# Reordering TensorE and ScalarE work within each slot of the autocorrelation and FFN pipeline: interleaved weight-spectrum and transpose groups, row statistics, gate setup, and reuse of the V spectra

A Trainium2 kernel in raw Bass, reviewed for correctness before it was run.

## The reference

~~~python
import numpy as np
import jax
import jax.numpy as jnp
def _softmax(x, axis=-1):
    return jax.nn.softmax(x, axis=axis)
def _gelu(x):
    return jax.nn.gelu(x, approximate=True)
def _silu(x):
    return jax.nn.silu(x)
def _sigmoid(x):
    return jax.nn.sigmoid(x)
def _layernorm(x, axis=-1, eps=1e-05):
    m = jnp.mean(x, axis=axis, keepdims=True)
    v = jnp.var(x, axis=axis, keepdims=True)
    return (x - m) / jnp.sqrt(v + eps)
def _scatter_add(tgt, idx, src, axis=0):
    return tgt.at[idx].add(src)
def _segment_sum(src, seg, n):
    return jax.ops.segment_sum(src, seg, n)
kernel_name = 'mk_flamingo_gated_d1_seqx_r4_828ff6'
def setup_inputs(seed: int=0):
    np.random.seed(seed)
    _w = jnp.asarray
    def _rec_inputs():
        import jax
        import jax.numpy as jnp
        _rk = jax.random.key(seed)
        x = -0.000125 + 0.9999 * jax.random.normal(jax.random.fold_in(_rk, 1), (8, 256, 1024), jnp.float32)
        _lenS = 256 - jax.random.randint(jax.random.fold_in(_rk, 7), (8,), 0, max(1, 256 // 4) + 1, jnp.int32)
        _lenS2 = 256 - jax.random.randint(jax.random.fold_in(_rk, 8), (8,), 0, max(1, 256 // 4) + 1, jnp.int32)
        _ctx_4096P = jax.random.normal(jax.random.fold_in(_rk, 11), (8, 16, 1024), jnp.float32)
        _ctx_4096c = jax.random.dirichlet(jax.random.fold_in(_rk, 511), 0.3 * jnp.ones((16,), jnp.float32), (8, 256))
        _ctx_4096t = jnp.einsum('bsk,bkd->bsd', _ctx_4096c, _ctx_4096P)
        _ctx_4096t = _ctx_4096t * jax.lax.rsqrt(jnp.mean(jnp.square(_ctx_4096t)) + 1e-12) * 0.953939
        ctx_4096 = -1.52775e-05 + 0.999936 * (_ctx_4096t + 0.3 * jax.random.normal(jax.random.fold_in(_rk, 611), (8, 256, 1024), jnp.float32))
        _g = jax.random.normal(jax.random.fold_in(_rk, 9001), (2, 1), jnp.float32)
        _g = jnp.sign(_g) * jnp.maximum(jnp.abs(_g), 1.0) + (_g == 0) * 1.0
        g_xattn = _g[0]
        g_ffn = _g[1]
        return (x, ctx_4096, g_xattn, g_ffn)
    x, ctx_4096, g_xattn, g_ffn = _rec_inputs()
    def _L0_xattn_setup():
        import jax, jax.numpy as jnp
        import numpy as np
        H = 8
        C = 2
        def _autocorrelation(Q, K, V):
            B, L, D = Q.shape
            d = D // H
            q = Q.reshape(B, L, H, d).transpose(0, 2, 1, 3)
            k = K.reshape(B, L, H, d).transpose(0, 2, 1, 3)
            v = V.reshape(B, L, H, d).transpose(0, 2, 1, 3)
            qf = jnp.fft.fft(q, axis=2)
            kf = jnp.fft.fft(k, axis=2)
            corr = jnp.fft.ifft(qf * jnp.conj(kf), axis=2).real
            topk = int(C * np.log(L))
            w, idx = jax.lax.top_k(corr.transpose(0, 1, 3, 2), topk)
            w = jax.nn.softmax(w, axis=-1)
            pos = jnp.arange(L)[:, None]
            out = jnp.zeros_like(v)
            for i in range(topk):
                g = jnp.minimum(idx[:, :, None, :, i] + pos, L - 1)
                out = out + w[:, :, None, :, i] * jnp.take_along_axis(v, g, axis=2)
            return out.transpose(0, 2, 1, 3).reshape(B, L, D)
        key = jax.random.key(seed)
        k1, k2, k3 = jax.random.split(key, 3)
        B, L, D = (16, 128, 1024)
        Q = jax.random.normal(k1, (B, L, D), dtype=jnp.float32)
        K = jax.random.normal(k2, (B, L, D), dtype=jnp.float32)
        V = jax.random.normal(k3, (B, L, D), dtype=jnp.float32)
        return {'Q': Q, 'K': K, 'V': V}
    _L0_xattn_all = _L0_xattn_setup()
    _L0_xattn_in = {k: v for k, v in _L0_xattn_all.items() if k in ()}
    del _L0_xattn_all
    def _L0_ffn_setup():
        import jax, jax.numpy as jnp
        import numpy as np
        B_SZ, S, D_IN, D_OUT = (4, 1024, 1024, 1024)
        E, R = (16, 16)
        key = jax.random.key(seed)
        ks = jax.random.split(key, 6)
        x = jax.random.normal(ks[0], (B_SZ, S, D_IN), dtype=jnp.float32)
        W = jax.random.normal(ks[1], (D_OUT, D_IN), dtype=jnp.float32) * (1.0 / np.sqrt(D_IN))
        b = jax.random.normal(ks[2], (D_OUT,), dtype=jnp.float32) * 0.01
        A = jax.random.normal(ks[3], (E, R, D_IN), dtype=jnp.float32) * (1.0 / np.sqrt(D_IN))
        Bw = jax.random.normal(ks[4], (E, D_OUT, R), dtype=jnp.float32) * (1.0 / np.sqrt(R))
        probs = jax.random.uniform(ks[5], (E,), dtype=jnp.float32)
        probs = probs / jnp.sum(probs)
        return {'x': x, 'W': W, 'b': b, 'A': A, 'B': Bw, 'probs': probs}
    _L0_ffn_all = _L0_ffn_setup()
    _L0_ffn_in = {k: v for k, v in _L0_ffn_all.items() if k in ('W', 'b', 'A', 'B', 'probs')}
    del _L0_ffn_all
    return {'x': x, 'ctx_4096': ctx_4096, 'g_xattn': g_xattn, 'g_ffn': g_ffn, 'L0_ffn_W': _L0_ffn_in['W'], 'L0_ffn_b': _L0_ffn_in['b'], 'L0_ffn_A': _L0_ffn_in['A'], 'L0_ffn_B': _L0_ffn_in['B'], 'L0_ffn_probs': _L0_ffn_in['probs']}
def reference(x, ctx_4096, g_xattn, g_ffn, L0_ffn_W, L0_ffn_b, L0_ffn_A, L0_ffn_B, L0_ffn_probs):
    import jax
    import jax.numpy as jnp
    def _L0_xattn_ref(Q, K, V):
        import jax, jax.numpy as jnp
        import numpy as np
        H = 8
        C = 2
        def _autocorrelation(Q, K, V):
            B, L, D = Q.shape
            d = D // H
            q = Q.reshape(B, L, H, d).transpose(0, 2, 1, 3)
            k = K.reshape(B, L, H, d).transpose(0, 2, 1, 3)
            v = V.reshape(B, L, H, d).transpose(0, 2, 1, 3)
            qf = jnp.fft.fft(q, axis=2)
            kf = jnp.fft.fft(k, axis=2)
            corr = jnp.fft.ifft(qf * jnp.conj(kf), axis=2).real
            topk = int(C * np.log(L))
            w, idx = jax.lax.top_k(corr.transpose(0, 1, 3, 2), topk)
            w = jax.nn.softmax(w, axis=-1)
            pos = jnp.arange(L)[:, None]
            out = jnp.zeros_like(v)
            for i in range(topk):
                g = jnp.minimum(idx[:, :, None, :, i] + pos, L - 1)
                out = out + w[:, :, None, :, i] * jnp.take_along_axis(v, g, axis=2)
            return out.transpose(0, 2, 1, 3).reshape(B, L, D)
        return _autocorrelation(Q, K, V)
    def _L0_ffn_ref(x, W, b, A, B, probs):
        import jax, jax.numpy as jnp
        import numpy as np
        B_SZ, S, D_IN, D_OUT = (4, 1024, 1024, 1024)
        E, R = (16, 16)
        out = jnp.einsum('bsd,od->bso', x, W) + b
        h = jnp.einsum('bsd,erd->bser', x, A)
        contrib = jnp.einsum('bser,e,eor->bso', h, probs, B)
        return out + contrib
    x = x + jnp.tanh(g_xattn[0]) * _L0_xattn_ref(_layernorm(x, axis=-1), ctx_4096, ctx_4096)
    x = x + jnp.tanh(g_ffn[0]) * _L0_ffn_ref(_layernorm(x, axis=-1), L0_ffn_W, L0_ffn_b, L0_ffn_A, L0_ffn_B, L0_ffn_probs)
    return x
_drawn_inputs = setup_inputs
def setup_inputs(seed=0):
    import zlib
    import numpy as np
    out = dict(_drawn_inputs(seed))
    spreads = {}
    factors = {'L0_ffn_b': 8.0}
    for name, (base, spread) in spreads.items():
        noise = np.random.default_rng([zlib.crc32(name.encode()), seed]).standard_normal(out[name].shape)
        drawn = base * np.exp(spread * noise) if base else spread * noise
        out[name] = jnp.asarray(drawn.astype(out[name].dtype))
    for name, factor in factors.items():
        out[name] = (out[name] * factor).astype(out[name].dtype)
    return out
~~~

## The kernel before

This version passed the check below.

~~~python
from contextlib import ExitStack
import concourse.bass as bass
from concourse import mybir
F32 = mybir.dt.float32
F32R = mybir.dt.float32r
BF16 = mybir.dt.bfloat16
ALU = mybir.AluOpType
ACT = mybir.ActivationFunctionType
P = 128
BATCH, L, D = 8, 256, 1024
HALF = D // 2
UNITS = 2 * BATCH
TILES = HALF // P
KD = D // P
E, R = 16, 16
TOPK = 11
GONE = -3.0e38
EPS = 1e-5
FC, FS, NC, NS, IDENT = 0, P, 2 * P, 3 * P, 4 * P
MASK, NSIN = IDENT + P, IDENT + P + 1
CORR_C, CORR_S = NSIN + 1, NSIN + 1 + L
OUT = CORR_S + L
TABLE = OUT + 4 * L
T_FILLS = 6
XW_FILLS = 5
P1_STEPS = 4
P2_STEPS = 5
TOP_STEPS = 23
RS_STEPS = (5, 4)
FIX_STEPS = 4
RING = 4
PREPARED_PE = {(-1, "scores"): (0, 2), (-1, "end"): (2, 4), (0, "values"): (4, 8), (0, "scores"): (8, 10),
               (0, "end"): (10, 11), (1, "values"): (11, 16)}
PREPARED_ACT = {(-1, "scores"): (0, 2), (0, "softmax"): (2, 6), (0, "values"): (6, 7), (0, "scores"): (7, 9), (0, "end"): (9, 11),
                (1, "softmax"): (11, 16)}
PREPARED_DVE = {(-1, "end"): (0, 2), (0, "max"): (2, 3), (0, "replaced"): (3, 4), (0, "max again"): (4, 5),
                (0, "replaced again"): (5, 6), (0, "weights"): (6, 7), (0, "scores"): (7, 9), (0, "end"): (9, 11),
                (1, "max"): (11, 12), (1, "replaced"): (12, 13), (1, "max again"): (13, 14),
                (1, "replaced again"): (14, 16)}
def live(v, n):
    return not isinstance(v, int) or 0 <= v < n
def some(v):
    return not isinstance(v, int) or v > 0
def most(v, n):
    return min(v, n) if isinstance(v, int) else v
def blocks(prepared, slot, place):
    return range(*prepared.get((slot, place), (0, 0))) if isinstance(slot, int) else ()
def apart(eng, turns):
    eng.sem_inc(turns, 1)
def build(nc, x, ctx_kv, v_last, g_attn, g_ffn, W, bias, A, B, probs, table, out):
    with ExitStack() as ctx:
        def sb(name, shape, dt=F32):
            return ctx.enter_context(nc.sbuf_tensor(name, shape, dt))
        def sem(name):
            return ctx.enter_context(nc.semaphore(name))
        tab = sb("tab", [P, TABLE])
        w_hi = sb("w_hi", [P, KD, D], F32R)
        w_lo = sb("w_lo", [P, KD, D], F32R)
        xr = sb("xr", [P, RING, 2, D])
        qh = sb("qh", [P, 2, HALF])
        vt = sb("vt", [P, 2, D])
        vl = sb("vl", [P, D])
        eq, oq, ev, ov = (sb(n, [P, HALF]) for n in ("eq", "oq", "ev", "ov"))
        Q = sb("Q", [P, 2, HALF])
        Q_cross = sb("Q_cross", [P, 2, HALF])
        V = sb("V", [P, 2, 4, HALF])
        Wsp = sb("Wsp", [P, 4, HALF])
        W_cross = sb("W_cross", [P, 4, HALF])
        wfold = sb("wfold", [P, 2, HALF])
        corr = sb("corr", [P, TILES, L])
        left = sb("left", [P, TILES, L])
        prob = sb("prob", [P, TILES, L])
        top = sb("top", [P, TILES, 16])
        top_rel = sb("top_rel", [P, TILES, TOPK])
        top_exp = sb("top_exp", [P, TILES, TOPK])
        top_sum, log_sum, exp_bias = (sb(n, [P, TILES]) for n in ("top_sum", "log_sum", "exp_bias"))
        xhat = sb("xhat", [P, D])
        xT_hi = sb("xT_hi", [P, KD, P], F32R)
        xT_lo = sb("xT_lo", [P, KD, P], F32R)
        gbias = sb("gbias", [P, D])
        row_sum, row_sq, minus_mean = (sb(n, [P, 2]) for n in ("row_sum", "row_sq", "minus_mean"))
        stats, mv = sb("stats", [P, 2, 2, 6]), sb("mv", [P, 2, 2])
        var_eps = [sb(f"var_eps{n}", [P, 2]) for n in (1, 2)]
        rstd = [sb(f"rstd{n}", [P, 2]) for n in (1, 2)]
        shift = [sb(f"shift{n}", [P, 2]) for n in (1, 2)]
        consts = sb("consts", [P, 7, 2])
        g_in, g_t = sb("g_in", [P, 2]), sb("g_t", [P, 2])
        pr = sb("pr", [P, 2])
        t_ps, xw_ps, c_ps, fo_ps = (ctx.enter_context(nc.psum_tensor(n, [P, 2, 512], F32))
                                    for n in ("t_ps", "xw_ps", "c_ps", "fo_ps"))
        pB = xr[:, 3, :, :]
        A_sb = [xhat, gbias]
        spare = [xr[:, 2, :, :].rearrange("p r d -> p (r d)")
                 ] + [a[:, :, :].rearrange("p k n -> p (k n)") for a in (Wsp, W_cross)]
        W_rows = [spare[k // 2 % 3][:, k % 2 * D:(k % 2 + 1) * D] for k in range(KD)]
        ident = tab[:, IDENT:IDENT + P]
        mask = tab[:, MASK:MASK + 1]
        ld_tab, ld_x, ld_v, ld_vl, ld_g = (sem(n) for n in ("ld_tab", "ld_x", "ld_v", "ld_vl", "ld_g"))
        ld_B, ld_A, ld_probs, ld_bias = (sem(n) for n in ("ld_B", "ld_A", "ld_probs", "ld_bias"))
        ld_W = [sem(f"ld_W{k}") for k in range(KD)]
        ld_basis = sem("ld_basis")
        st_out = [sem("st_lo"), sem("st_hi")]
        g_ready, gbias_ready, basis_ready, consts_ready = (sem(n) for n in ("g_ready", "gbias_ready", "basis_ready",
                                                                           "consts_ready"))
        pB_done, prep_full, prep_sum, prep_hi, prep_lo = (sem(n) for n in ("pB_done", "prep_full", "prep_sum",
                                                                          "prep_hi", "prep_lo"))
        xw_full, xw_evac, t_full, t_evac = (sem(n) for n in ("xw_full", "xw_evac", "t_full", "t_evac"))
        ft_full, ft_hi, ft_lo, f_full, f_evac = (sem(n) for n in ("ft_full", "ft_hi", "ft_lo", "f_full", "f_evac"))
        o_full, x1_step, c_full, c_evac = (sem(n) for n in ("o_full", "x1_step", "c_full", "c_evac"))
        top_step, top_act, exp_done = (sem(n) for n in ("top_step", "top_act", "exp_done"))
        p1_step, p2_step, nyq1, nyq2, fix_step = (sem(n) for n in ("p1_step", "p2_step", "nyq1", "nyq2", "fix_step"))
        sum_done, sq_done, stats_done, mv_done = (sem(n) for n in ("sum_done", "sq_done", "stats_done", "mv_done"))
        rs_step = [sem("rs1_step"), sem("rs2_step")]
        qhat_done, q_fold, kv_fold, xhat_done, gb_added = (sem(n) for n in ("qhat_done", "q_fold", "kv_fold",
                                                                           "xhat_done", "gb_added"))
        act_turns, dve_turns, sp_turns = (sem(n) for n in ("act_turns", "dve_turns", "sp_turns"))
        block = ctx.enter_context(nc.Block())
        def x_tile(b, r):
            return xr[:, b & (RING - 1), r, :]
        def x_half(b, r, h):
            return xr[:, b & (RING - 1), r, h * HALF:(h + 1) * HALF]
        def all_slots(eng, slot):
            for i in (-1, 0, 1):
                slot(i, 0)
                slot(i, 1)
            with eng.Fori(2, 7) as i:
                slot(i, 0)
                slot(i, 1)
            for i in (7, 8, 9):
                slot(i, 0)
                slot(i, 1)
        @block.sync
        def _(sp):
            sp.dma_start(xr[:, 0, :, :], x[0]).then_inc(ld_x, 16)
            sp.dma_start(tab[:, 0:CORR_C], table[:, 0:CORR_C]).then_inc(ld_tab, 16)
            sp.dma_start(vt[:, :, :], ctx_kv[0]).then_inc(ld_v, 16)
            sp.dma_start(g_in[:, 0:1], g_attn.partition_broadcast(P)).then_inc(ld_g, 16)
            sp.dma_start(g_in[:, 1:2], g_ffn.partition_broadcast(P)).then_inc(ld_g, 16)
            sp.dma_start(vl[:, :], v_last[0].partition_broadcast(P)).then_inc(ld_vl, 16)
            for q in range(2):
                sp.dma_start(pr[:, q:q + 1],
                             probs[q * 8:(q + 1) * 8].unsqueeze(1).broadcast_to((8, R)).unsqueeze(2)
                             ).then_inc(ld_probs, 16)
            sp.dma_start(pB, B.rearrange("(a p) o -> p a o", p=P)).then_inc(ld_B, 16)
            for q in range(2):
                sp.dma_start(A_sb[q][:, :], A.rearrange("e r d -> (e r) d")[q * P:(q + 1) * P]).then_inc(ld_A, 16)
            sp.dma_start(tab[:, CORR_C:TABLE], table[:, CORR_C:TABLE]).then_inc(ld_basis, 16)
            for k in range(6):
                sp.dma_start(W_rows[k], W[k * P:(k + 1) * P]).then_inc(ld_W[k], 16)
            sp.wait_ge(ld_x, 16)
            sp.dma_start(xr[:, 1, :, :], x[1]).then_inc(ld_x, 16)
            sp.wait_ge(kv_fold, 4)
            sp.wait_ge(ld_v, 16)
            sp.dma_start(vt[:, :, :], ctx_kv[1]).then_inc(ld_v, 16)
            for k in (6, 7):
                sp.wait_ge(prep_lo, 2 * (k - 5))
                sp.dma_start(W_rows[k], W[k * P:(k + 1) * P]).then_inc(ld_W[k], 16)
            def body(i):
                if live(i - 2, BATCH):
                    sp.wait_ge(f_evac, 2 * (i - 2) + 2)
                    apart(sp, sp_turns)
                    sp.dma_start(out[i - 2, 1], x_tile(i - 2, 1)).then_inc(st_out[1], 16)
                if live(i + 1, BATCH):
                    sp.wait_ge(fix_step, FIX_STEPS * (2 * i + 2))
                    sp.wait_ge(ld_vl, 16 * (i + 1))
                    sp.dma_start(vl[:, :], v_last[i + 1].partition_broadcast(P)).then_inc(ld_vl, 16)
                if live(i - 1, BATCH):
                    sp.wait_ge(f_evac, 2 * (i - 1) + 1)
                    apart(sp, sp_turns)
                    sp.dma_start(out[i - 1, 0], x_tile(i - 1, 0)).then_inc(st_out[0], 16)
                if live(i + 2, BATCH):
                    sp.wait_ge(kv_fold, 4 * (i + 2))
                    apart(sp, sp_turns)
                    sp.wait_ge(ld_v, 16 * (i + 2))
                    sp.dma_start(vt[:, :, :], ctx_kv[i + 2]).then_inc(ld_v, 16)
                    if not isinstance(i, int) or i >= 2:
                        for r in range(2):
                            sp.wait_ge(st_out[r], 16 * (i - 1))
                    else:
                        sp.wait_ge(prep_lo, 2 * KD)
                    sp.wait_ge(ld_x, 16 * (i + 2))
                    apart(sp, sp_turns)
                    sp.dma_start(xr[:, (i + 2) & (RING - 1), :, :], x[i + 2]).then_inc(ld_x, 16)
            body(0)
            sp.dma_start(gbias[:, :], bias.partition_broadcast(P)).then_inc(ld_bias, 16)
            body(1)
            with sp.Fori(2, 6) as i:
                body(i)
            for i in (6, 7, 8, 9):
                body(i)
            for r in range(2):
                sp.wait_ge(st_out[r], 16 * BATCH)
        @block.tensor
        def _(pe):
            mm = nc.tensor.matmul
            pe.wait_ge(ld_tab, 16)
            def prepare_weights(u, place):
                for n in blocks(PREPARED_PE, u, place):
                    k, q = n // 2, n % 2
                    cols = slice(q * HALF, (q + 1) * HALF)
                    if n == 0:
                        pe.wait_ge(ld_A, 32)
                        pe.wait_ge(pB_done, 2)
                    if n >= 2:
                        pe.wait_ge(prep_sum, n - 1)
                    for a in range(2):
                        last = mm(fo_ps[:, q, :], A_sb[a][:, k * P:(k + 1) * P], pB[:, a, cols],
                                  start=(a == 0), stop=(a == 1))
                    last.then_inc(prep_full, 1)
            def transform(v, fills):
                for k in fills:
                    c, src = ((FC, eq), (FS, oq), (FC, ev), (FS, ov), (NC, ov), (NS, ev))[k]
                    if k >= 2 or some(v):
                        pe.wait_ge(t_evac, T_FILLS * v + k - 1)
                    mm(t_ps[:, k % 2, :], tab[:, c:c + P], src[:, :], start=True, stop=True).then_inc(t_full, 1)
            def slot(i, s):
                u = 2 * i + s
                v = u - 1
                if live(v, UNITS):
                    pe.wait_ge(top_step, TOP_STEPS * (v + 1))
                    if some(v):
                        pe.wait_ge(xw_evac, XW_FILLS * v)
                    for f in range(2):
                        for t in range(TILES):
                            last = nc.tensor.transpose(xw_ps[:, f, t * P:(t + 1) * P],
                                                       prob[:, t, f * P:(f + 1) * P], ident)
                    last.then_inc(xw_full, 1)
                j = u - 3
                if live(u + 1, UNITS):
                    if some(j) and live(j, UNITS):
                        pe.wait_ge(ft_lo, j)
                    pe.wait_ge(q_fold, 2 * (u + 2))
                    transform(u + 1, (0, 1))
                if live(v, UNITS):
                    for k, (c, f) in enumerate(((FC, 0), (FS, 1), (NC, 1), (NS, 0))):
                        pe.wait_ge(xw_evac, XW_FILLS * v + max(k, 1))
                        mm(xw_ps[:, k % 2, :], tab[:, c:c + P], wfold[:, f, :],
                           start=True, stop=True).then_inc(xw_full, 1)
                if live(j, UNITS):
                    pe.wait_ge(xhat_done, j + 1)
                    pe.wait_ge(t_evac, most(T_FILLS * (u + 1) + 2, T_FILLS * UNITS))
                    if some(j):
                        pe.wait_ge(ft_lo, j)
                    for f in range(2):
                        for k in range(4):
                            last = nc.tensor.transpose(t_ps[:, f, k * P:(k + 1) * P],
                                                       xhat[:, (4 * f + k) * P:(4 * f + k + 1) * P], ident)
                        last.then_inc(ft_full, 1)
                    pe.wait_ge(x1_step, most(u - 1, UNITS))
                    if some(j):
                        pe.wait_ge(f_evac, j)
                    for k in range(KD):
                        if k % 4 == 0:
                            pe.wait_ge(ft_hi, 2 * j + k // 4 + 1)
                        for wt in (w_hi, w_lo):
                            for q in range(2):
                                mm(fo_ps[:, q, :], xT_hi[:, k, :], wt[:, k, q * HALF:(q + 1) * HALF],
                                   start=(k == 0 and wt is w_hi), stop=False)
                    pe.wait_ge(ft_lo, j + 1)
                    for q in range(2):
                        for k in range(KD):
                            last = mm(fo_ps[:, q, :], xT_lo[:, k, :], w_hi[:, k, q * HALF:(q + 1) * HALF],
                                      start=False, stop=(k == KD - 1))
                    last.then_inc(f_full, 1)
                prepare_weights(u, "values")
                v = u + 1
                if live(v, UNITS):
                    pe.wait_ge(kv_fold, 2 * (v + 1))
                    if live(j, UNITS):
                        pe.wait_ge(ft_lo, j + 1)
                    transform(v, (2, 3, 4, 5))
                v = u - 1
                if live(v, UNITS):
                    pe.wait_ge(p2_step, P2_STEPS * (v + 1))
                    pe.wait_ge(nyq2, v + 1)
                    if some(v):
                        pe.wait_ge(x1_step, v)
                    else:
                        pe.wait_ge(basis_ready, 1)
                        pe.wait_ge(prep_sum, 2 * KD)
                    if live(j, UNITS):
                        pe.wait_ge(f_evac, j + 1)
                    for r in range(2):
                        for k, spec in enumerate((Wsp[:, 0, :], W_cross[:, 0, :], Wsp[:, 2, :], W_cross[:, 2, :])):
                            c = OUT + k * L + r * P
                            last = mm(fo_ps[:, r, :], tab[:, c:c + P], spec, start=(k == 0), stop=(k == 3))
                    last.then_inc(o_full, 1)
                prepare_weights(u, "scores")
                v = u + 1
                if live(v, UNITS):
                    if isinstance(u, int) and u == -1:
                        pe.wait_ge(ld_basis, 16)
                    pe.wait_ge(p1_step, P1_STEPS * (v + 1))
                    pe.wait_ge(nyq1, v + 1)
                    if some(v):
                        pe.wait_ge(c_evac, 2 * v)
                    for n in range(2):
                        for t in (2 * n, 2 * n + 1):
                            ps = c_ps[:, n, (t % 2) * L:(t % 2 + 1) * L]
                            mm(ps, Q[:, 0, t * P:(t + 1) * P], tab[:, CORR_C:CORR_C + L], start=True, stop=False)
                            last = mm(ps, Q_cross[:, 0, t * P:(t + 1) * P], tab[:, CORR_S:CORR_S + L],
                                      start=False, stop=True)
                        last.then_inc(c_full, 1)
                prepare_weights(u, "end")
            all_slots(pe, slot)
        @block.scalar
        def _(act):
            def prepare_weights(u, place):
                for n in blocks(PREPARED_ACT, u, place):
                    k, q = n // 2, n % 2
                    cols = slice(q * HALF, (q + 1) * HALF)
                    act.wait_ge(prep_sum, n + 1)
                    nc.scalar.activation(w_hi[:, k, cols], W_rows[k][:, cols], ACT.Copy, scale=g_t[:, 1:2]
                                         ).then_inc(prep_hi, 1)
            def gates():
                act.wait_ge(ld_g, 32)
                nc.scalar.activation(g_t[:, :], g_in[:, :], ACT.Tanh).then_inc(g_ready, 1)
                act.preload_act_table_set("natural_log_exp_and_others")
            def gated_basis():
                act.wait_ge(g_ready, 1)
                act.wait_ge(ld_basis, 16)
                nc.scalar.activation(tab[:, OUT:OUT + 4 * L], tab[:, OUT:OUT + 4 * L], ACT.Copy,
                                     scale=g_t[:, 0:1]).then_inc(basis_ready, 1)
            def normalize(r, b, j):
                act.wait_ge(rs_step[1], RS_STEPS[1] * (b + 1))
                if some(j):
                    act.wait_ge(ft_full, 2 * j)
                apart(act, act_turns)
                nc.scalar.activation(xhat[:, :], x_tile(b, r), ACT.Identity, bias=shift[1][:, r:r + 1],
                                     scale=rstd[1][:, r:r + 1]).then_inc(xhat_done, 1)
            def copy_spectra(v, fills, h):
                for k in fills:
                    act.wait_ge(t_full, T_FILLS * v + k + 1)
                    if k == 0 and some(v):
                        act.wait_ge(c_full, 2 * v)
                    if k == 2 and some(v - 1):
                        act.wait_ge(p2_step, P2_STEPS * (v - 1))
                    dst = Q[:, k, :] if k < 2 else V[:, h, k - 2, :]
                    nc.scalar.activation(dst, t_ps[:, k % 2, :], ACT.Copy).then_inc(t_evac, 1)
            def slot(i, s):
                u = 2 * i + s
                v = u - 1
                if live(v, UNITS):
                    act.wait_ge(xw_full, XW_FILLS * v + 1)
                    nc.scalar.activation(wfold[:, :, :], xw_ps[:, :, :], ACT.Copy).then_inc(xw_evac, 1)
                if live(u + 1, UNITS):
                    copy_spectra(u + 1, (0, 1), 1 - s)
                if s == 1 and live(i - 1, BATCH):
                    normalize(0, i - 1, 2 * (i - 1))
                if live(v, UNITS):
                    for k in range(4):
                        act.wait_ge(xw_full, XW_FILLS * v + k + 2)
                        if k == 0 and some(v):
                            act.wait_ge(o_full, v)
                        elif k == 0:
                            act.wait_ge(prep_lo, 8)
                        nc.scalar.activation(Wsp[:, k, :], xw_ps[:, k % 2, :], ACT.Copy).then_inc(xw_evac, 1)
                j = u - 3
                if live(j, UNITS):
                    for f in range(2):
                        act.wait_ge(ft_full, 2 * j + f + 1)
                        nc.scalar.activation(xT_hi[:, 4 * f:4 * f + 4, :],
                                             t_ps[:, f, :].rearrange("p (k n) -> p k n", k=4),
                                             ACT.Copy).then_inc(ft_hi, 1)
                prepare_weights(u, "softmax")
                if live(u, UNITS):
                    act.wait_ge(top_step, TOP_STEPS * u + 13)
                    nc.scalar.activation(top_exp[:, :, :], top_rel[:, :, :], ACT.Exp).then_inc(top_act, 1)
                    act.wait_ge(top_step, TOP_STEPS * u + 19)
                    nc.scalar.activation(log_sum[:, :], top_sum[:, :], ACT.Ln).then_inc(top_act, 1)
                    act.wait_ge(top_step, TOP_STEPS * u + 20)
                    for t in range(TILES):
                        nc.scalar.activation(prob[:, t, :], corr[:, t, :], ACT.Exp,
                                             bias=exp_bias[:, t:t + 1]).then_inc(exp_done, 1)
                if s == 0 and live(i + 1, BATCH):
                    scrap = qh[:, :, :].bitcast(BF16)
                    act.wait_ge(ld_x, 16 * (i + 2))
                    if some(i + 1):
                        act.wait_ge(q_fold, 4 * (i + 1))
                        act.wait_ge(rs_step[0], RS_STEPS[0] * (i + 1))
                    apart(act, act_turns)
                    for r in range(2):
                        nc.scalar.activation(scrap[:, r, :], x_tile(i + 1, r), ACT.Identity,
                                             accum_out=row_sum[:, r:r + 1]).then_inc(sum_done, 1)
                    act.wait_ge(rs_step[0], RS_STEPS[0] * (i + 1) + 1)
                    apart(act, act_turns)
                    for r in range(2):
                        nc.scalar.activation(scrap[:, r, :], x_tile(i + 1, r), ACT.Square,
                                             bias=minus_mean[:, r:r + 1],
                                             accum_out=row_sq[:, r:r + 1]).then_inc(sq_done, 1)
                prepare_weights(u, "values")
                v = u + 1
                if live(v, UNITS):
                    copy_spectra(v, (2, 3, 4, 5), 1 - s)
                if isinstance(u, int) and u == -1:
                    gated_basis()
                w = u + 2
                if live(w, UNITS):
                    act.wait_ge(rs_step[0], RS_STEPS[0] * (i + 2))
                    if some(w):
                        act.wait_ge(q_fold, 2 * w)
                    apart(act, act_turns)
                    for r in range(2):
                        nc.scalar.activation(qh[:, r, :], x_half(i + 1, r, s), ACT.Identity,
                                             bias=shift[0][:, r:r + 1],
                                             scale=rstd[0][:, r:r + 1]).then_inc(qhat_done, 1)
                prepare_weights(u, "scores")
                v = u + 1
                if live(v, UNITS):
                    for n in range(2):
                        act.wait_ge(c_full, 2 * v + n + 1)
                        nc.scalar.activation(corr[:, 2 * n:2 * n + 2, :],
                                             c_ps[:, n, :].rearrange("p (t l) -> p t l", t=2),
                                             ACT.Copy).then_inc(c_evac, 1)
                prepare_weights(u, "end")
                if s == 1 and live(i - 1, BATCH):
                    normalize(1, i - 1, 2 * (i - 1) + 1)
            gates()
            all_slots(act, slot)
        @block.vector
        def _(dve):
            tt = nc.vector.tensor_tensor
            stt = nc.vector.scalar_tensor_tensor
            def expert_weights():
                dve.wait_ge(ld_probs, 32)
                dve.wait_ge(ld_B, 16)
                for a in range(2):
                    tt(pB[:, a, :], pB[:, a, :], pr[:, a:a + 1].broadcast_to((P, D)), ALU.mult
                       ).then_inc(pB_done, 1)
            def prepare_weights(u, place):
                for n in blocks(PREPARED_DVE, u, place):
                    k, q = n // 2, n % 2
                    rows = W_rows[k][:, q * HALF:(q + 1) * HALF]
                    dve.wait_ge(ld_W[k], 16)
                    dve.wait_ge(prep_full, n + 1)
                    tt(rows, fo_ps[:, q, :], rows, ALU.add).then_inc(prep_sum, 1)
                    for m in ([n - 1] if n >= 1 else []) + ([n] if n == 2 * KD - 1 else []):
                        k, q = m // 2, m % 2
                        cols = slice(q * HALF, (q + 1) * HALF)
                        dve.wait_ge(prep_hi, m + 1)
                        stt(out=w_lo[:, k, cols], in0=W_rows[k][:, cols], scalar=g_t[:, 1:2],
                            in1=w_hi[:, k, cols].bitcast(F32), op0=ALU.mult, op1=ALU.subtract).then_inc(prep_lo, 1)
            def layer_stats(b, h):
                if h == 0 and some(b):
                    dve.wait_ge(mv_done, 2 * b)
                apart(dve, dve_turns)
                for r in range(2):
                    nc.vector.bn_stats(stats[:, r, h, :], x_half(b, r, h)).then_inc(stats_done, 1)
                if h == 1:
                    if some(b):
                        dve.wait_ge(rs_step[1], RS_STEPS[1] * b)
                    dve.wait_ge(stats_done, 4 * (b + 1))
                    apart(dve, dve_turns)
                    for r in range(2):
                        nc.vector.bn_aggr(mv[:, r, :], stats[:, r, :, :]).then_inc(mv_done, 1)
            def slot(i, s):
                u = 2 * i + s
                base = TOP_STEPS * u
                if live(u, UNITS):
                    dve.wait_ge(c_evac, 2 * (u + 1))
                    apart(dve, dve_turns)
                    for t in range(TILES):
                        nc.vector.max(top[:, t, 0:8], corr[:, t, :]).then_inc(top_step, 1)
                    prepare_weights(u, "max")
                    dve.wait_ge(top_step, base + 4)
                    apart(dve, dve_turns)
                    for t in range(TILES):
                        nc.vector.match_replace(left[:, t, :], top[:, t, 0:8], corr[:, t, :], GONE
                                                ).then_inc(top_step, 1)
                    prepare_weights(u, "replaced")
                    dve.wait_ge(top_step, base + 8)
                    apart(dve, dve_turns)
                    for t in range(TILES):
                        nc.vector.max(top[:, t, 8:16], left[:, t, :]).then_inc(top_step, 1)
                    prepare_weights(u, "max again")
                    dve.wait_ge(top_step, base + 12)
                    tt(top_rel[:, :, :], top[:, :, 0:TOPK], top[:, :, 0:1].broadcast_to((P, TILES, TOPK)),
                       ALU.subtract).then_inc(top_step, 1)
                    nc.vector.memset(top[:, :, TOPK:16], GONE).then_inc(top_step, 1)
                    dve.wait_ge(top_step, base + 14)
                    apart(dve, dve_turns)
                    for t in range(TILES):
                        nc.vector.match_replace(left[:, t, :], top[:, t, 8:16], left[:, t, :], GONE
                                                ).then_inc(top_step, 1)
                    prepare_weights(u, "replaced again")
                j = u - 3
                if live(j, UNITS):
                    dve.wait_ge(ft_hi, 2 * j + 2)
                    tt(xT_lo[:, :, :].rearrange("p k n -> p (k n)"), t_ps[:, :, :].rearrange("p f n -> p (f n)"),
                       xT_hi[:, :, :].rearrange("p k n -> p (k n)").bitcast(F32), ALU.subtract).then_inc(ft_lo, 1)
                if live(u, UNITS):
                    dve.wait_ge(top_act, 2 * u + 1)
                    nc.vector.reduce_sum(top_sum[:, :], top_exp[:, :, :], mybir.AxisListType.X
                                         ).then_inc(top_step, 1)
                v = u - 1
                p2 = P2_STEPS * v
                h = 1 - s
                if live(v, UNITS):
                    def pairs(a):
                        return a.rearrange("p (g c) n -> p g c n", g=2)
                    dve.wait_ge(xw_evac, XW_FILLS * (v + 1))
                    dve.wait_ge(fix_step, FIX_STEPS * (v + 1))
                    if some(v):
                        dve.wait_ge(o_full, v)
                    else:
                        dve.wait_ge(prep_lo, 12)
                    tt(pairs(W_cross[:, :, :]), pairs(V[:, h, :, :]), pairs(Wsp[:, :, :])[:, :, ::-1, :],
                       ALU.mult).then_inc(p2_step, 1)
                if live(u, UNITS):
                    dve.wait_ge(top_act, 2 * u + 2)
                    stt(out=exp_bias[:, :], in0=log_sum[:, :], scalar=-1.0, in1=top[:, :, 0],
                        op0=ALU.mult, op1=ALU.subtract).then_inc(top_step, 1)
                if live(v, UNITS):
                    dve.wait_ge(p2_step, p2 + 1)
                    tt(Wsp[:, :, :], V[:, h, :, :], Wsp[:, :, :], ALU.mult).then_inc(p2_step, 1)
                    tt(W_cross[:, 0::2, :], W_cross[:, 0::2, :], W_cross[:, 1::2, :], ALU.subtract
                       ).then_inc(p2_step, 1)
                    dve.wait_ge(p2_step, p2 + 2)
                    stt(out=Wsp[:, 0, :], in0=Wsp[:, 1, :], scalar=mask, in1=Wsp[:, 0, :], op0=ALU.mult,
                        op1=ALU.add).then_inc(p2_step, 1)
                    tt(Wsp[:, 2, :], Wsp[:, 2, :], Wsp[:, 3, :], ALU.add).then_inc(p2_step, 1)
                if live(u, UNITS):
                    dve.wait_ge(exp_done, TILES * (u + 1))
                    stt(out=left[:, :, :], in0=left[:, :, :], scalar=0.95 * GONE, in1=prob[:, :, :],
                        op0=ALU.is_le, op1=ALU.mult).then_inc(top_step, 1)
                    dve.wait_ge(top_step, base + 21)
                    for f, op in enumerate((ALU.add, ALU.subtract)):
                        tt(prob[:, :, f * P:(f + 1) * P], left[:, :, 0:P], left[:, :, L - 1:P - 1:-1],
                           op).then_inc(top_step, 1)
                prepare_weights(u, "weights")
                if live(j, UNITS):
                    b, r = (i - 2, 1) if s == 0 else (i - 1, 0)
                    dve.wait_ge(gb_added, j + 1)
                    dve.wait_ge(f_full, j + 1)
                    tt(x_tile(b, r), x_tile(b, r), fo_ps[:, :, :].rearrange("p q n -> p (q n)"), ALU.add
                       ).then_inc(f_evac, 1)
                v = u + 1
                if live(v, UNITS):
                    p1 = P1_STEPS * v
                    K = V[:, h, 0:2, :]
                    if isinstance(u, int) and u == -1:
                        dve.wait_ge(ld_tab, 16)
                    dve.wait_ge(t_evac, T_FILLS * v + 4)
                    if some(v):
                        dve.wait_ge(c_full, 2 * v)
                    tt(Q_cross[:, :, :], Q[:, :, :], K[:, ::-1, :], ALU.mult).then_inc(p1_step, 1)
                    dve.wait_ge(p1_step, p1 + 1)
                    tt(Q[:, :, :], Q[:, :, :], K, ALU.mult).then_inc(p1_step, 1)
                    tt(Q_cross[:, 0, :], Q_cross[:, 0, :], Q_cross[:, 1, :], ALU.subtract).then_inc(p1_step, 1)
                    dve.wait_ge(p1_step, p1 + 2)
                    stt(out=Q[:, 0, :], in0=Q[:, 1, :], scalar=mask, in1=Q[:, 0, :], op0=ALU.mult, op1=ALU.add
                        ).then_inc(p1_step, 1)
                prepare_weights(u, "scores")
                w = u + 2
                if live(w, UNITS):
                    if some(w):
                        dve.wait_ge(t_full, T_FILLS * w)
                    dve.wait_ge(ld_v, 16 * (i + 2))
                    kv = [vt[:, r, s * HALF:(s + 1) * HALF] for r in range(2)]
                    tt(ev[:, :], kv[0], kv[1], ALU.add).then_inc(kv_fold, 1)
                    tt(ov[:, :], kv[0], kv[1], ALU.subtract).then_inc(kv_fold, 1)
                if isinstance(u, int) and u == -2:
                    expert_weights()
                prepare_weights(u, "end")
                v = u - 1
                if live(v, UNITS):
                    b = i - 1 if s == 0 else i
                    dve.wait_ge(o_full, v + 1)
                    rows = xr[:, b & (RING - 1), :, h * HALF:(h + 1) * HALF]
                    tt(rows, rows, fo_ps[:, :, :], ALU.add).then_inc(x1_step, 1)
                    dve.wait_ge(x1_step, v + 1)
                    layer_stats(b, h)
            all_slots(dve, slot)
        @block.gpsimd
        def _(pool):
            ptt = nc.gpsimd.tensor_tensor
            for c, value in enumerate((-0.5, EPS, -1.0, float(L), 1.0 / D, -1.0 / D, 1.0)):
                nc.gpsimd.memset(consts[:, c, :], value).then_inc(consts_ready, 1)
            pool.wait_ge(consts_ready, 7)
            one_row = consts[0:1, 6, 0:1].broadcast_to((1, HALF))
            minus_half, eps, minus_one, steps, one_dth, minus_dth = (consts[:, c, :] for c in range(6))
            def query_scales(b):
                step, done = rs_step[0], RS_STEPS[0] * b
                pool.wait_ge(sum_done, 2 * (b + 1))
                ptt(minus_mean[:, :], row_sum[:, :], minus_dth, ALU.mult).then_inc(step, 1)
                pool.wait_ge(sq_done, 2 * (b + 1))
                ptt(var_eps[0][:, :], row_sq[:, :], one_dth, ALU.mult).then_inc(step, 1)
                pool.wait_ge(step, done + 2)
                ptt(var_eps[0][:, :], var_eps[0][:, :], eps, ALU.add).then_inc(step, 1)
                pool.wait_ge(step, done + 3)
                ptt(rstd[0][:, :], var_eps[0][:, :], minus_half, ALU.pow).then_inc(step, 1)
                pool.wait_ge(step, done + 4)
                ptt(shift[0][:, :], minus_mean[:, :], rstd[0][:, :], ALU.mult).then_inc(step, 1)
            def row_scales(b):
                step, done = rs_step[1], RS_STEPS[1] * b
                pool.wait_ge(mv_done, 2 * (b + 1))
                ptt(var_eps[1][:, :], mv[:, :, 1], eps, ALU.add).then_inc(step, 1)
                pool.wait_ge(step, done + 1)
                ptt(rstd[1][:, :], var_eps[1][:, :], minus_half, ALU.pow).then_inc(step, 1)
                pool.wait_ge(step, done + 2)
                ptt(shift[1][:, :], mv[:, :, 0], rstd[1][:, :], ALU.mult).then_inc(step, 1)
                pool.wait_ge(step, done + 3)
                ptt(shift[1][:, :], shift[1][:, :], minus_one, ALU.mult).then_inc(step, 1)
            def gated_bias(b, r, j):
                pool.wait_ge(xhat_done, j + 1)
                ptt(x_tile(b, r), x_tile(b, r), gbias[:, :], ALU.add).then_inc(gb_added, 1)
            def slot(i, s):
                u = 2 * i + s
                if s == 1 and live(i - 1, BATCH):
                    if isinstance(i, int) and i == 1:
                        pool.wait_ge(ld_bias, 16)
                        pool.wait_ge(g_ready, 1)
                        ptt(gbias[:, :], gbias[:, :], g_t[:, 1:2].broadcast_to((P, D)), ALU.mult
                            ).then_inc(gbias_ready, 1)
                        pool.wait_ge(gbias_ready, 1)
                    gated_bias(i - 1, 0, 2 * (i - 1))
                v = u - 1
                if live(v, UNITS):
                    pool.wait_ge(p2_step, P2_STEPS * (v + 1))
                    ptt(W_cross[0:1, 0, :], Wsp[0:1, 1, :], one_row, ALU.mult).then_inc(nyq2, 1)
                if s == 0 and live(i + 1, BATCH):
                    if some(i + 1):
                        pool.wait_ge(qhat_done, 4 * (i + 1))
                    query_scales(i + 1)
                v = u + 1
                if live(v, UNITS):
                    pool.wait_ge(p1_step, P1_STEPS * (v + 1))
                    ptt(Q_cross[0:1, 0, :], Q[0:1, 1, :], one_row, ALU.mult).then_inc(nyq1, 1)
                w = u + 2
                if live(w, UNITS):
                    if some(w):
                        pool.wait_ge(t_full, T_FILLS * (w - 1) + 2)
                    pool.wait_ge(qhat_done, 2 * (w + 1))
                    ptt(eq[:, :], qh[:, 0, :], qh[:, 1, :], ALU.add).then_inc(q_fold, 1)
                    ptt(oq[:, :], qh[:, 0, :], qh[:, 1, :], ALU.subtract).then_inc(q_fold, 1)
                if s == 0 and live(i - 1, BATCH):
                    if some(i - 1):
                        pool.wait_ge(xhat_done, 2 * (i - 1))
                    row_scales(i - 1)
                v = u + 1
                if live(v, UNITS):
                    h = 1 - s
                    b = i if s == 0 else i + 1
                    cols = slice(h * HALF, (h + 1) * HALF)
                    fix = FIX_STEPS * v
                    pool.wait_ge(ld_vl, 16 * (b + 1))
                    ptt(vl[0:1, cols], vl[0:1, cols], steps[0:1, 0:1].broadcast_to((1, HALF)), ALU.mult
                        ).then_inc(fix_step, 1)
                    pool.wait_ge(fix_step, fix + 1)
                    ptt(V[0:1, h, 0, :], V[0:1, h, 0, :], vl[0:1, cols], ALU.add).then_inc(fix_step, 1)
                    pool.wait_ge(fix_step, fix + 2)
                    ptt(vl[:, cols], vl[:, cols], tab[:, NSIN:NSIN + 1].broadcast_to((P, HALF)), ALU.mult
                        ).then_inc(fix_step, 1)
                    pool.wait_ge(fix_step, fix + 3)
                    pool.wait_ge(t_evac, T_FILLS * (v + 1))
                    ptt(V[:, h, 3, :], V[:, h, 3, :], vl[:, cols], ALU.add).then_inc(fix_step, 1)
                if s == 1 and live(i - 1, BATCH):
                    gated_bias(i - 1, 1, 2 * (i - 1) + 1)
            all_slots(pool, slot)
def constants():
    import numpy as np
    f = np.arange(P)
    n = f + 0.5
    sine_f = f.copy()
    sine_f[0] = P
    odd = (2 * f + 1) * np.pi / L
    t = np.arange(L)
    rows = np.concatenate([t[:P], t[:P - 1:-1]])
    cos, sin = 2 * np.cos(2 * np.pi * np.outer(f, t) / L), -2 * np.sin(2 * np.pi * np.outer(f, t) / L)
    cos[0], sin[0] = 1.0, (-1.0) ** t
    scale = 1.0 / L
    parts = [
        np.cos(2 * np.pi * np.outer(n, f) / L), np.sin(2 * np.pi * np.outer(n, sine_f) / L),
        np.cos(np.outer(n, odd)), np.sin(np.outer(n, odd)),
        np.eye(P), (f > 0)[:, None], (-1.0 / np.sin(odd / 2) / np.where(f == 0, L, 1))[:, None],
        cos * scale, sin * scale,
        cos[:, rows] * scale / 2, sin[:, rows] * scale / 2,
        np.cos(np.outer(odd, rows)) * scale, -np.sin(np.outer(odd, rows)) * scale,
    ]
    return np.ascontiguousarray(np.concatenate(parts, axis=1).astype(np.float32))
def kernel(**inputs):
    import numpy as np
    import concourse.bacc as bacc
    from concourse.bass_utils import run_bass_kernel_spmd
    def paired(a):
        return np.ascontiguousarray(np.stack([a[:, :P], a[:, :P - 1:-1]], axis=2))
    data = {k: np.asarray(v) for k, v in inputs.items()}
    arrays = {
        "x": paired(data["x"]), "ctx": paired(data["ctx_4096"]),
        "v_last": np.ascontiguousarray(data["ctx_4096"][:, L - 1, :]),
        "g_xattn": data["g_xattn"], "g_ffn": data["g_ffn"], "W": data["L0_ffn_W"].T, "b": data["L0_ffn_b"],
        "A": data["L0_ffn_A"],
        "B": data["L0_ffn_B"].transpose(0, 2, 1).reshape(E * R, D), "probs": data["L0_ffn_probs"], "table": constants(),
    }
    arrays = {f"in_{k}": np.ascontiguousarray(v) for k, v in arrays.items()}
    nc = bacc.Bacc("TRN2", target_bir_lowering=False, num_devices=1)
    args = [nc.dram_tensor(k, v.shape, mybir.dt.from_np(v.dtype), kind="ExternalInput").ap()
            for k, v in arrays.items()]
    out = nc.dram_tensor("out", (BATCH, 2, P, D), F32, kind="ExternalOutput").ap()
    build(nc, *args, out)
    r = run_bass_kernel_spmd(nc, [arrays], core_ids=[0])
    got = r.results[0]["out"]
    return np.concatenate([got[:, 0], got[:, 1, ::-1]], axis=1)
~~~

## The change

The change shortens stalls between TensorE and ScalarE without altering the arithmetic. The four weight-spectrum matmuls and two transpose groups of a slot alternate on TensorE, and ScalarE drains them in the same order. The first normalization of a batch moves ahead of the query-spectrum copies, the next batch's row statistics move after the V-spectrum copies while the pipeline fills, and the tanh gates move off the head of the ScalarE queue. ScalarE also starts overwriting a V half once both multiplies that read it have finished, instead of waiting for the whole product sequence.

~~~diff
--- before.py
+++ after.py
@@ -230,23 +230,25 @@
                     if some(j) and live(j, UNITS):
                         pe.wait_ge(ft_lo, j)
                     pe.wait_ge(q_fold, 2 * (u + 2))
                     transform(u + 1, (0, 1))
-                if live(v, UNITS):
-                    for k, (c, f) in enumerate(((FC, 0), (FS, 1), (NC, 1), (NS, 0))):
-                        pe.wait_ge(xw_evac, XW_FILLS * v + max(k, 1))
-                        mm(xw_ps[:, k % 2, :], tab[:, c:c + P], wfold[:, f, :],
-                           start=True, stop=True).then_inc(xw_full, 1)
-                if live(j, UNITS):
-                    pe.wait_ge(xhat_done, j + 1)
-                    pe.wait_ge(t_evac, most(T_FILLS * (u + 1) + 2, T_FILLS * UNITS))
-                    if some(j):
-                        pe.wait_ge(ft_lo, j)
-                    for f in range(2):
+                for f in range(2):
+                    if live(v, UNITS):
+                        for k, (c, fold) in list(enumerate(((FC, 0), (FS, 1), (NC, 1), (NS, 0))))[2 * f:2 * f + 2]:
+                            pe.wait_ge(xw_evac, XW_FILLS * v + max(k, 1))
+                            mm(xw_ps[:, k % 2, :], tab[:, c:c + P], wfold[:, fold, :],
+                               start=True, stop=True).then_inc(xw_full, 1)
+                    if live(j, UNITS):
+                        if f == 0:
+                            pe.wait_ge(xhat_done, j + 1)
+                            pe.wait_ge(t_evac, most(T_FILLS * (u + 1) + 2, T_FILLS * UNITS))
+                            if some(j):
+                                pe.wait_ge(ft_lo, j)
                         for k in range(4):
                             last = nc.tensor.transpose(t_ps[:, f, k * P:(k + 1) * P],
                                                        xhat[:, (4 * f + k) * P:(4 * f + k + 1) * P], ident)
                         last.then_inc(ft_full, 1)
+                if live(j, UNITS):
                     pe.wait_ge(x1_step, most(u - 1, UNITS))
                     if some(j):
                         pe.wait_ge(f_evac, j)
                     for k in range(KD):
@@ -333,32 +335,52 @@
                     act.wait_ge(t_full, T_FILLS * v + k + 1)
                     if k == 0 and some(v):
                         act.wait_ge(c_full, 2 * v)
                     if k == 2 and some(v - 1):
-                        act.wait_ge(p2_step, P2_STEPS * (v - 1))
+                        act.wait_ge(p2_step, P2_STEPS * (v - 2) + 2)
                     dst = Q[:, k, :] if k < 2 else V[:, h, k - 2, :]
                     nc.scalar.activation(dst, t_ps[:, k % 2, :], ACT.Copy).then_inc(t_evac, 1)
+            def next_rows(i):
+                scrap = qh[:, :, :].bitcast(BF16)
+                act.wait_ge(ld_x, 16 * (i + 2))
+                if some(i + 1):
+                    act.wait_ge(q_fold, 4 * (i + 1))
+                    act.wait_ge(rs_step[0], RS_STEPS[0] * (i + 1))
+                apart(act, act_turns)
+                for r in range(2):
+                    nc.scalar.activation(scrap[:, r, :], x_tile(i + 1, r), ACT.Identity,
+                                         accum_out=row_sum[:, r:r + 1]).then_inc(sum_done, 1)
+                act.wait_ge(rs_step[0], RS_STEPS[0] * (i + 1) + 1)
+                apart(act, act_turns)
+                for r in range(2):
+                    nc.scalar.activation(scrap[:, r, :], x_tile(i + 1, r), ACT.Square,
+                                         bias=minus_mean[:, r:r + 1],
+                                         accum_out=row_sq[:, r:r + 1]).then_inc(sq_done, 1)
             def slot(i, s):
                 u = 2 * i + s
+                if isinstance(u, int) and u == -1:
+                    gates()
                 v = u - 1
                 if live(v, UNITS):
                     act.wait_ge(xw_full, XW_FILLS * v + 1)
                     nc.scalar.activation(wfold[:, :, :], xw_ps[:, :, :], ACT.Copy).then_inc(xw_evac, 1)
+                if s == 1 and live(i - 1, BATCH):
+                    normalize(0, i - 1, 2 * (i - 1))
                 if live(u + 1, UNITS):
                     copy_spectra(u + 1, (0, 1), 1 - s)
-                if s == 1 and live(i - 1, BATCH):
-                    normalize(0, i - 1, 2 * (i - 1))
-                if live(v, UNITS):
-                    for k in range(4):
+                def copy_weight_spectra(fills):
+                    for k in fills:
                         act.wait_ge(xw_full, XW_FILLS * v + k + 2)
                         if k == 0 and some(v):
                             act.wait_ge(o_full, v)
                         elif k == 0:
                             act.wait_ge(prep_lo, 8)
                         nc.scalar.activation(Wsp[:, k, :], xw_ps[:, k % 2, :], ACT.Copy).then_inc(xw_evac, 1)
                 j = u - 3
-                if live(j, UNITS):
-                    for f in range(2):
+                for f in range(2):
+                    if live(v, UNITS):
+                        copy_weight_spectra((2 * f, 2 * f + 1))
+                    if live(j, UNITS):
                         act.wait_ge(ft_full, 2 * j + f + 1)
                         nc.scalar.activation(xT_hi[:, 4 * f:4 * f + 4, :],
                                              t_ps[:, f, :].rearrange("p (k n) -> p k n", k=4),
                                              ACT.Copy).then_inc(ft_hi, 1)
@@ -371,28 +393,17 @@
                     act.wait_ge(top_step, TOP_STEPS * u + 20)
                     for t in range(TILES):
                         nc.scalar.activation(prob[:, t, :], corr[:, t, :], ACT.Exp,
                                              bias=exp_bias[:, t:t + 1]).then_inc(exp_done, 1)
-                if s == 0 and live(i + 1, BATCH):
-                    scrap = qh[:, :, :].bitcast(BF16)
-                    act.wait_ge(ld_x, 16 * (i + 2))
-                    if some(i + 1):
-                        act.wait_ge(q_fold, 4 * (i + 1))
-                        act.wait_ge(rs_step[0], RS_STEPS[0] * (i + 1))
-                    apart(act, act_turns)
-                    for r in range(2):
-                        nc.scalar.activation(scrap[:, r, :], x_tile(i + 1, r), ACT.Identity,
-                                             accum_out=row_sum[:, r:r + 1]).then_inc(sum_done, 1)
-                    act.wait_ge(rs_step[0], RS_STEPS[0] * (i + 1) + 1)
-                    apart(act, act_turns)
-                    for r in range(2):
-                        nc.scalar.activation(scrap[:, r, :], x_tile(i + 1, r), ACT.Square,
-                                             bias=minus_mean[:, r:r + 1],
-                                             accum_out=row_sq[:, r:r + 1]).then_inc(sq_done, 1)
+                early = not live(j, UNITS) and u != -2
+                if s == 0 and live(i + 1, BATCH) and not early:
+                    next_rows(i)
                 prepare_weights(u, "values")
                 v = u + 1
                 if live(v, UNITS):
                     copy_spectra(v, (2, 3, 4, 5), 1 - s)
+                if s == 0 and live(i + 1, BATCH) and early:
+                    next_rows(i)
                 if isinstance(u, int) and u == -1:
                     gated_basis()
                 w = u + 2
                 if live(w, UNITS):
@@ -414,9 +425,8 @@
                                              ACT.Copy).then_inc(c_evac, 1)
                 prepare_weights(u, "end")
                 if s == 1 and live(i - 1, BATCH):
                     normalize(1, i - 1, 2 * (i - 1) + 1)
-            gates()
             all_slots(act, slot)
         @block.vector
         def _(dve):
             tt = nc.vector.tensor_tensor
~~~

## The check

The check is the build for the chip, then a run in the instruction-level simulator with its race detector on. The run must end, and the outputs must be finite and agree with the reference within bounds. The ways it can end:

A. it passes
B. a data race: two accesses to the same memory (SBUF, PSUM or DRAM) that nothing orders, a PSUM bank conflict among them
C. a semaphore race: a wait that different increments can meet, or an increment or clear that is not ordered with a wait and can change what the wait sees
D. deadlock or hang: instructions wait on each other for ever, whether the build finds the cycle, the simulator stops, or the run times out
E. NaN or inf turns up in an output or on the way
F. wrong values: finite, but they differ from the reference by more than the check allows
G. a read of memory that was never written or still holds another tile's data, or an access out of bounds
H. the build refuses the kernel: no space, an operand or instruction that the hardware rules do not allow, or a check of the builder such as low-precision accumulation
I. the chip stops the program with an error

## The review, before the run

**V reuse (the relaxed wait).** `copy_spectra` now waits for `P2_STEPS * (v - 2) + 2`.
- V half `h` was last used by unit v-2. Its final VectorE readers are p2 step 1 (`pairs(V[:, h, :, :])`) and step 2 (`Wsp[:, :, :], V[:, h, :, :]`). Steps 3 to 5 touch only Wsp and W_cross, apart from the mask column.
- Unit v-2 starts from 5(v-2), so +2 is exactly the second multiply. For v=2 the wait is 2; for v=15 it is 67.
- GpSimd's edits of V for unit v-2 precede step 1 through `fix_step`. The p1 reads come earlier on VectorE.
- Step 3 follows step 2 with no wait between them, but both increments come from one in-order queue. The passing version already has this shape: ScalarE waits for `top_step` +13 while the memset behind it makes +14.
- Wsp does not rely on the old wait. Its rewrite waits for `o_full`, and TensorE reaches that only after all five p2 steps and `nyq2`.

**Interleaved groups.**
- TensorE order is k0, k1, T0, k2, k3, T1. ScalarE order is w0, w1, x0, w2, w3, x1.
- The slice `[2 * f:2 * f + 2]` keeps k global, so the waits on `xw_evac` are 5v+1, +1, +2, +3. `xw_full` still gains 1+4 per unit and `ft_full` 2.
- k2 overwrites bank 0 after w0, and k3 overwrites bank 1 after w1.
- T0 waits once for `t_evac` at 6(u+1)+2, which frees both t_ps banks. T1 needs no further wait, because nothing else writes t_ps between them.
- x0 reads bank 0 while T1 writes bank 1. VectorE reads both only after `ft_hi` 2j+2, and the next transform waits for `ft_lo` j+1.
- The rename to `fold` avoids shadowing `f`. `copy_weight_spectra` closes over `v`, and its calls precede `v = u + 1`.

**Normalize before the query spectra.**
- In slot (i,1), `normalize(0, …)` needs `rs_step[1]` from GpSimd slot (i,0), which needs `mv_done` from the end of VectorE slot (i,0).
- Nothing in slot (i,0) on any engine waits for ScalarE slot (i,1), so the new edge closes no cycle.
- xhat is protected by `ft_full` 2j. For j=0, its earlier use as `A_sb[0]` is ordered by the statistics chain behind `o_full`, which follows the weight preparation on TensorE.

**Row statistics.**
- `early` changes the place only at u=0 and u=2. In the loop `live(j)` is True, so the old position remains. u=-2 is excluded explicitly.
- At u=0, `next_rows(0)` needs `ld_x` 32, `q_fold` 4 and `rs_step` 5, all produced earlier. At u=2 it needs 48, 8 and 10.
- The `ld_x` 48 load needs `prep_lo` 16, finished in VectorE slot 1.
- GpSimd blocks in `query_scales` until the sums arrive. The preceding spectrum copies need only TensorE and, at u=2, `p2_step` 7. Neither depends on that GpSimd work.
- The scratch view of qh still follows the `q_fold` wait.

**Gates and activation tables.**
- At u=-2 only Identity and Square run. The Trainium skill's "ScalarE: Activation LUTs" says cheap functions fill every set and that the compiler places a load where one is missing.
- Tanh and the explicit preload still precede the first Exp and the loop.
- `gated_basis` in the same slot waits for `g_ready` before g_t is read. The w_hi copies follow it, and VectorE gets g_t through `prep_hi`. GpSimd waits for `g_ready` directly.

**Other checks.** Weight-preparation counts are unchanged. At u=0, VectorE's p1 needs `t_evac` 10, which now arrives before the statistics. prob is rewritten after the `xw_full` wait that follows its transposes. corr is rewritten after `c_full`. Shapes, dtypes and arithmetic are unchanged, and no new buffer is read unwritten.

**Least trust:** the relaxed `p2_step` wait, because it removes ordering and depends on step 2 being the last V reader. The listing confirms that it is.

Chances: A 93%, B 2.5%, C 1%, D 2%, E 0.3%, F 0.5%, G 0.2%, H 0.4%, I 0.1%.
Forecast: A.

## The result

The version passed the check.

## Which parts matter

Each of these was run through the same check:

- the change without its part at lines 234 to 244 (from `if live(v, UNITS):`) of the kernel before: passed the check

## Why

**The relaxed V wait.** `act.wait_ge(p2_step, P2_STEPS * (v - 2) + 2)` guards ScalarE's refill of a V half.
- The half last belonged to unit v-2. Its last readers are the first two p2 multiplies, into `W_cross[:, :, :]` and `Wsp[:, :, :]`. The remaining three p2 steps do not touch V: they use Wsp, W_cross and the mask column.
- For v = 3, copied in the slot u = 2, the wait is 7: five from unit 0 and two from unit 1. The old value was 10.
- The count names the right instruction because all five increments come from one in-order VectorE queue. Step 3 is issued right behind step 2, and VectorE's own `dve.wait_ge(p2_step, p2 + 2)` already relied on this in the version before.
- A +1 would have let ScalarE overwrite V while the second multiply could still read it (not run).

**The interleaved groups.** Within a unit the `xw_evac` marks are 5v+1 for the wfold copy and 5v+2 to 5v+5 for the four Wsp copies.
- TensorE's third and fourth matmuls wait for 5v+2 and 5v+3, the first two Wsp copies. ScalarE issues both before its first `xT_hi` copy.
- TensorE issues matmuls 0 and 1, transpose group 0, matmuls 2 and 3, group 1. ScalarE drains in that order.
- The run without lines 234 to 244 keeps TensorE's old order, four matmuls and then both groups, against ScalarE's new order. It passed. ScalarE's half therefore passed the check with either TensorE order, as the counts predict.
- One finer split would not work. Suppose TensorE kept its old order, with matmul 3 before transpose group 0, and ScalarE put the first `xT_hi` copy before the second Wsp copy. ScalarE would wait at the `xT_hi` copy for group 0, and TensorE would wait at matmul 3 for the Wsp copy behind it. That is a deadlock (not run).
- For PSUM, ScalarE may read bank 0 of t_ps while group 1 writes bank 1. The single `t_evac` wait at f = 0 covers both banks, since T_FILLS*(u+1)+2 counts the copies of both query spectra.

**Normalize ahead of the query copies.** In slot (i, 1) it waits for `rs_step[1]`.
- GpSimd makes that in slot (i, 0), after `mv_done` from the end of VectorE's slot (i, 0). No engine's work in that slot waits for ScalarE's next slot.
- The overwrite of xhat still waits for `ft_full` 2j, both transpose groups of every earlier tile.

**Row statistics.** `early` changes the place only at u = 0 and u = 2; the flag is also true at u = -1, 1 and 19, where `s == 0` fails and `next_rows` does not run. In the `Fori` body j is symbolic, so `live` returns True and the old place is kept.
- GpSimd reaches `query_scales` before that slot's `nyq1`, `q_fold` and `fix_step` work, so it idles until the sums arrive.
- ScalarE's copies in front of the sums need none of that later GpSimd work. At u = 2 they need `p2_step` 7, which rests on `fix_step` 8, made by GpSimd in slot 0.

**Gates.** `gates()` opens slot -1. `gated_basis` waits for `g_ready` later in the same slot, and the first `w_hi` copies follow it. Placed after `gated_basis`, the gates would leave ScalarE waiting for its own later increment (not run).

**Not settled.** Only the TensorE part was left out by itself. The relaxed wait, the moved normalize, the statistics and the gates passed together and were not run one by one. No timing is shown, so whether the reorder saves time is open.

## On a chip

The pass does not show that the right activation tables are active after the gates move: the Trainium skill's "ScalarE: Activation LUTs" says a function missing from the active set gives wrong results without a fault, and that the compiler normally places a load to prevent it. Whether the simulator models table contents is not shown, and no chip run is shown.

## The review in hindsight

The forecast was right. The deciding step was listing the readers of V: "Its final VectorE readers are p2 step 1 (`pairs(V[:, h, :, :])`) and step 2", followed by "Steps 3 to 5 touch only Wsp and W_cross." That turned the one removed ordering into a count, 5(v-2)+2, which the code confirms.

The review also handled the interleave by count rather than by the look of the two lists, giving the `xw_evac` waits as 5v+1, +1, +2, +3. Those numbers explain the run with TensorE's old order as well, because the fourth matmul needs only the second Wsp copy, and ScalarE makes that before it waits for the slot's first `xhat` transpose group.

It supported the +2 wait with a precedent on another semaphore, `top_step` +13 with the memset at +14. A closer one was available: VectorE's own `dve.wait_ge(p2_step, p2 + 2)` is issued after steps 2 and 3 in the version before. The conclusion is the same.

The sentence "Nothing in slot (i,0) on any engine waits for ScalarE slot (i,1)" is true but was stated without the walk through the queues.

## What to carry to other kernels

When a wait is relaxed to an earlier count, list every reader and writer of the buffer and check that the last one lies at or before the new count, that the increments come in order from one queue, and that no other buffer relied on the old wait. When two engines hand banks to each other and one order is changed, write the wait of each item as a count and find its producer in the other queue. Here ScalarE's new order passed with both the old and the new TensorE order, because the `xw_evac` waits of the third and fourth matmuls name copies that ScalarE issues before it waits for that slot's `xhat` transpose groups.
